# A change to a kernel

A Trainium2 kernel in raw Bass. Each change is traced through the code before it is run; then its result is given, and at the end why.

## The inputs

From the reference program:

~~~python
kernel_name = 'mk_adaln_d1_jaxref_r4_e0b12a'
_drawn_inputs = setup_inputs
def setup_inputs(seed: int=0):
    np.random.seed(seed)
    _w = jnp.asarray
    def _L0_attn_setup():
        import jax, jax.numpy as jnp
        import numpy as np
        key = jax.random.key(seed)
        k1, k2, k3 = jax.random.split(key, 3)
        N, S, D = (8, 512, 256)
        x = jax.random.normal(k1, (N, S, D), dtype=jnp.float32)
        std = np.sqrt(2.0 / D).astype(np.float32)
        w_lhs = jax.random.normal(k2, (1, 1, D), dtype=jnp.float32) * std
        w_rhs = jax.random.normal(k3, (1, 1, D), dtype=jnp.float32) * std
        return {'x': x, 'w_lhs': w_lhs, 'w_rhs': w_rhs}
    _L0_attn_in = _L0_attn_setup()
    def _L0_ffn_setup():
        import jax, jax.numpy as jnp
        import numpy as np
        HIDDEN = 256
        INTER = 1024
        key = jax.random.key(seed)
        k1, k2, k3, k4, k5 = jax.random.split(key, 5)
        hidden_states = jax.random.normal(k1, (4, 512, HIDDEN), dtype=jnp.float32)
        W1 = jax.random.normal(k2, (HIDDEN, INTER), dtype=jnp.float32) * (1.0 / np.sqrt(HIDDEN))
        b1 = jax.random.normal(k3, (INTER,), dtype=jnp.float32) * 0.02
        W2 = jax.random.normal(k4, (INTER, HIDDEN), dtype=jnp.float32) * (1.0 / np.sqrt(INTER))
        b2 = jax.random.normal(k5, (HIDDEN,), dtype=jnp.float32) * 0.02
        return {'hidden_states': hidden_states, 'W1': W1, 'b1': b1, 'W2': W2, 'b2': b2}
    _L0_ffn_in = _L0_ffn_setup()
    _L0_c = _w((lambda *s: np.random.randn(*s).astype(np.float32) * 0.05)(8, 256))
    _L0_wmod = _w((lambda *s: np.random.randn(*s).astype(np.float32) * 0.05)(256, 6 * 256) * 256 ** (-0.5))
    _d = {'L0_attn_x': _L0_attn_in['x'], 'L0_attn_w_lhs': _L0_attn_in['w_lhs'], 'L0_attn_w_rhs': _L0_attn_in['w_rhs'], 'L0_ffn_W1': _L0_ffn_in['W1'], 'L0_ffn_b1': _L0_ffn_in['b1'], 'L0_ffn_W2': _L0_ffn_in['W2'], 'L0_ffn_b2': _L0_ffn_in['b2'], 'L0_c': _L0_c, 'L0_wmod': _L0_wmod}
    _x0 = _d['L0_attn_x']
    _d['L0_attn_x'] = jax.random.normal(jax.random.fold_in(jax.random.key(seed), 1), (8, 1024, 256), dtype=_x0.dtype)
    del _x0
    return _d
def setup_inputs(seed=0):
    import zlib
    import numpy as np
    out = dict(_drawn_inputs(seed))
    spreads = {}
    factors = {'L0_attn_w_lhs': 8.0, 'L0_attn_w_rhs': 8.0, 'L0_ffn_b1': 8.0, 'L0_ffn_b2': 8.0}
    for name, (base, spread) in spreads.items():
        noise = np.random.default_rng([zlib.crc32(name.encode()), seed]).standard_normal(out[name].shape)
        drawn = base * np.exp(spread * noise) if base else spread * noise
        out[name] = jnp.asarray(drawn.astype(out[name].dtype))
    for name, factor in factors.items():
        out[name] = (out[name] * factor).astype(out[name].dtype)
    return out
~~~

## The kernel

This version passes the check below. Parts that the changes do not touch are left out, as marked.

~~~python
from contextlib import ExitStack
import concourse.bass as bass
from concourse import mybir
F32 = mybir.dt.float32
F32R = mybir.dt.float32r
ALU = mybir.AluOpType
ACT = mybir.ActivationFunctionType
P = 128
EPS = 1e-5
STEPS = {
    "pe": """
        F.0- F.1- SC.0 SC.1 SC.2 T2.1- SC.3 SC.4 F.2- SC.5 F.3- F.4- G.0- G.1- SC.6 SC.7 G.2- F.5- G.3- MB.0
# ... lines 13 to 24 left out
    """,
    "pool": """
        N2.1- F.0- F.1- F.2- F.3- XC.0 XC.1 XC.2 F.4- XC.3 F.5- F.6- L1.0+ F.7- F.8- N1.0+ F.9- F.10- F.11-
        F.12- L1.1+ N1.1+ L2.0 F.13- N2.0 F.14- F.15- L2.1
    """,
# ... lines 30 to 63 stand in the diff
    def __init__(self, orders, which, col_base, feature_base):
        suffixes = {"-": "prev", "+": "next"}
        self.steps = {}
        for engine, order in orders.items():
            self.steps[engine] = []
# ... lines 69 to 72 left out
        self.has = which
# ... lines 74 to 86 left out
    def add(name, which, col_base, feature_base, steps=STEPS):
# ... lines 88 to 96 left out
def block_kernel(nc, x, w_lhs, w_rhs, W1, b1, W2, b2, cT, wmod, out):
    NB, ROWS, D = x.shape
    FF = W1.shape[1]
    T = ROWS // P
    DK = D // P
    FT = FF // P
    HR = ROWS // 2
    HT = T // 2
    RING = 3
    VW = D + 2
# ... lines 107 to 110 left out
    PH = phases(NB)
    x_rows = x.rearrange("b (h t p) d -> b h p t d", p=P, h=2)
    out_rows = out.rearrange("b (h t p) d -> b h p t d", p=P, h=2)
    mod_rows = nc.dram_tensor("mod_rows", [NB, 4, D], F32, kind="Internal").ap()
    with ExitStack() as ctx:
        sb = lambda name, shape, dt=F32: ctx.enter_context(nc.sbuf_tensor(name, shape, dt))
        psum = lambda name, shape: ctx.enter_context(nc.psum_tensor(name, shape, F32))
        sem = lambda name: ctx.enter_context(nc.semaphore(name))
        ident = sb("ident", [P, P])
        W1hi, W1lo = sb("W1hi", [P, DK, FF], F32R), sb("W1lo", [P, DK, FF], F32R)
        W2hi, W2lo = sb("W2hi", [P, FT, D], F32R), sb("W2lo", [P, FT, D], F32R)
        b1T, b2T = sb("b1T", [P, FT]), sb("b2T", [P, DK])
# ... lines 123 to 133 stand in the diff
        ln1, ln2 = sb("ln1", [P, HT, D]), sb("ln2", [P, HT, D])
        featT = sb("featT", [P, DK, HR])
        hid = sb("hid", [P, 2, HR])
        hid_hi, hid_lo = sb("hid_hi", [P, RING, HR], F32R), sb("hid_lo", [P, RING, HR], F32R)
        h2hi, h2lo = sb("h2hi", [P, DK, ROWS], F32R), sb("h2lo", [P, DK, ROWS], F32R)
        stats, stats1 = sb("stats", [P, HT, 6]), sb("stats1", [P, HT, 6])
        mv1, nm1, rs1 = sb("mv1", [P, T, 2]), sb("nm1", [P, T]), sb("rs1", [P, T])
        mv2, nm2, rs2 = sb("mv2", [P, T, 2]), sb("nm2", [P, T]), sb("rs2", [P, T])
        var_eps, half_power = sb("var_eps", [P, HT]), sb("half_power", [P, HT])
        row_max = sb("row_max", [P, T])
# ... lines 144 to 151 stand in the diff
        sig1 = hid[:, 1, 64:64 + DK * NB].rearrange("p (k b) -> p k b", b=NB)
        sig2 = hid[:, 1, 128:128 + DK * NB].rearrange("p (k b) -> p k b", b=NB)
        signs = hid[:, 1, 256:256 + 2 * DK * NB].rearrange("p (m k b) -> p m k b", m=2, k=DK)
        mags = hid[:, 1, 320:320 + 2 * DK * NB].rearrange("p (m k b) -> p m k b", m=2, k=DK)
        row_cols = hid[:, 0, 256:256 + NB * 4 * DK]
        by_batch = hid[0:NB * 4 * DK, 0, 384:384 + P]
        score = [psum("score0", [P, ROWS]), psum("score1", [P, ROWS])]
        col = [psum("col0", [P, HR]), psum("col1", [P, HR])]
        acc = psum("acc", [P, 2, 2, D])
        mod_a_ps = score[1][:, 0:2 * DK * NB]
# ... lines 162 to 167 stand in the diff
        mods_stored = sem("mods_stored")
        ln1_in = sem("ln1_in")
        x_in = [sem("x_in0"), sem("x_in1")]
        attn_mod_in, gb_b2_in, gb_in = sem("attn_mod_in"), sem("gb_b2_in"), sem("gb_in")
        stored = [sem("stored0"), sem("stored1")]
        passed = sem("passed")
        const_ready, pool_const = sem("const_ready"), sem("pool_const")
        silu_step, sig_step = sem("silu_step"), sem("sig_step")
        modT_mm, mod_mm, mod_step = sem("modT_mm"), sem("mod_mm"), sem("mod_step")
        row_cols_ready = sem("row_cols_ready")
        modT_ready, mods_ready = sem("modT_ready"), sem("mods_ready")
        w_hi_ready, w_ready = sem("w_hi_ready"), sem("w_ready")
# ... lines 180 to 186 stand in the diff
        ln1_stats, ln1_mv, ln1_eps, ln1_rstd, ln1_done = sem("ln1_stats"), sem("ln1_mv"), sem("ln1_eps"), sem("ln1_rstd"), sem("ln1_done")
        ln2_eps, ln2_rstd, ln2_done = sem("ln2_eps"), sem("ln2_rstd"), sem("ln2_done")
        v_ln, v_hi, v_done = sem("v_ln"), sem("v_hi"), sem("v_done")
        col_done, col_read = sem("col_done"), sem("col_read")
        mod_a_ready, mod_b_ready = sem("mod_a_ready"), sem("mod_b_ready")
        feat_hi, feat_done = sem("feat_hi"), sem("feat_done")
        hid_hi_done, hid_lo_done = sem("hid_hi_done"), sem("hid_lo_done")
        acc_first_done, acc_done, acc_mul, out_done = sem("acc_first_done"), sem("acc_done"), sem("acc_mul"), sem("out_done")
        def wait(eng, semaphore, value):
            if not (isinstance(value, int) and value <= 0):
                eng.wait_ge(semaphore, value)
        def wait_apart(eng, semaphore, value):
            eng.wait_ge(semaphore, value)
            eng.sem_inc(passed, 1)
# ... lines 201 to 207 left out
        block = ctx.enter_context(nc.Block())
        @block.sync
        def _(sp):
            sp.sem_inc(stored[1], 16)
            wmod_rows = wmod.rearrange("(k p) n -> p k n", p=P)
# ... lines 213 to 226 stand in the diff
            def part(b, ph):
                f = b - 1
                if "this" in ph.has:
                    wait(sp, av_read, T * b)
                    sp.dma_start(attn_mod[:].rearrange("p a d -> p (a d)"),
                                 mod_rows[b, 0:2, :].rearrange("a d -> (a d)").partition_broadcast(P)).then_inc(attn_mod_in, 16)
                if "prev" in ph.has:
                    sp.dma_start(gb_all[:], mod_rows[f, 2, :].partition_broadcast(P)).then_inc(gb_in, 16)
                if "this" in ph.has:
                    if ph is not PH["first"]:
# ... lines 237 to 244 stand in the diff
                    sp.dma_start(out_rows[f, 0], x_mlp[:, 0:HT, :]).then_inc(stored[0], 16)
                if "next" in ph.has:
                    sp.wait_ge(col_done, ph.col_base(b) + ph.jobs(COL_JOBS, ("TH", 0)) + DK)
                    sp.dma_start(ln1[:], x_rows[b + 1, 1]).then_inc(ln1_in, 16)
                    sp.wait_ge(xg_done, T // 2 * b + 2)
                    sp.dma_start(x_cur[:, 0:HT, :], x_rows[b + 1, 0]).then_inc(x_in[0], 16)
# ... lines 251 to 263 left out
        def _(pe):
# ... lines 265 to 267 left out
            def modulation_by_feature(parts, modT):
                for n, m in enumerate(parts):
                    for k in range(DK):
                        for kk in range(DK):
                            last = nc.tensor.matmul(modT[:, (n * DK + k) * NB:(n * DK + k + 1) * NB],
# ... lines 273 to 290 stand in the diff
                def second_layer(i):
                    slot, it = i % RING, i % FT
                    pe.wait_ge(hid_hi_done, NF * f + i + 1)
                    if i == 0:
# ... lines 295 to 297 left out
                    for tiles in [range(HT)] if it < FT - 1 else [range(0, 2), range(2, HT)]:
# ... lines 299 to 304 left out
                        for t in tiles:
                            o, lo = acc[:, t // 2, t % 2, :], hid_lo[:, slot, t * P:(t + 1) * P]
                            last = nc.tensor.matmul(o, lo, W2hi[:, it, :], start=False, stop=(it == FT - 1), skip_group_check=True)
                        if tiles[-1] == 1:
                            last.then_inc(acc_first_done, 1)
                    last.then_inc(acc_done, 1)
                for kind, n in ph.steps["pe"]:
# ... lines 312 to 320 stand in the diff
                            pe.wait_ge(sub_done, T * b)
                        else:
                            pe.wait_ge(scores_read, T * b + n - 1)
                        at = first_col[n]
                        for lo_col in range(0, ROWS, HR):
                            start_col = max(at, lo_col)
# ... lines 327 to 337 stand in the diff
                        for i in range(at // P):
                            if i == at // P - 1:
                                pe.wait_ge(scores_read, T * b + i + 1)
                            last = nc.tensor.transpose(score[n % 2][:, i * P:(i + 1) * P], S[:, i, n * P:(n + 1) * P], ident[:])
                        last.then_inc(scores_done, 1)
                    elif kind == "F":
                        half, it = n // FT, n % FT
                        if it == 0:
                            pe.wait_ge(feat_done, features + DK * half)
                        pe.wait_ge(col_read, c - 1)
                        tile, cols = slice(it * P, (it + 1) * P), slice(half * HR, (half + 1) * HR)
                        for kk in range(DK):
                            nc.tensor.matmul(col[cb][:], W1hi[:, kk, tile], h2hi[:, kk, cols], start=(kk == 0), stop=False)
                            nc.tensor.matmul(col[cb][:], W1hi[:, kk, tile], h2lo[:, kk, cols], start=False, stop=False)
                            last = nc.tensor.matmul(col[cb][:], W1lo[:, kk, tile], h2hi[:, kk, cols], start=False, stop=(kk == DK - 1))
# ... lines 353 to 358 stand in the diff
                    elif kind == "MD":
                        pe.wait_ge(row_cols_ready, 1)
# ... lines 361 to 370 stand in the diff
                        for kk in range(DK):
                            wait(pe, col_read, c + kk - 1)
                            for t in range(HT):
                                last = nc.tensor.transpose(col[(cb + kk) % 2][:, t * P:(t + 1) * P], ln[:, t, kk * P:(kk + 1) * P], ident[:])
                            last.then_inc(col_done, 1)
                    elif kind == "MB":
                        if ph is PH["first"]:
                            pe.wait_ge(w_ready, 2)
                        pe.wait_ge(scores_read, T * b + T)
                        for j in range(T):
                            last = nc.tensor.transpose(max_ps[:, j * P:(j + 1) * P], row_max[:, j:j + 1].broadcast_to([P, P]), ident[:])
# ... lines 382 to 397 stand in the diff
            over_batches(pe, part)
        @block.scalar
        def _(act):
            act.wait_ge(c_in, 16)
            nc.scalar.activation(sig, cT_sb, ACT.Exp, scale=-1.0).then_inc(sig_step, 1)
            def part(b, ph):
                f = b - 1
                column, features = ph.col_base(b), ph.feature_base(b)
                for kind, n in ph.steps["act"]:
# ... lines 407 to 409 left out
                    if kind == "F":
# ... lines 411 to 413 left out
                        nc.scalar.activation(hid[:, n % 2, :], col[cb][:], ACT.Relu, bias=b1T[:, n % FT:n % FT + 1]).then_inc(col_read, 1)
                        act.wait_ge(col_read, c + 1)
                        if n >= RING:
                            act.wait_ge(acc_done, NF * f + n - RING + 1)
                        nc.scalar.activation(hid_hi[:, n % RING, :], hid[:, n % 2, :], ACT.Copy).then_inc(hid_hi_done, 1)
                    elif kind in ("TH", "T2"):
# ... lines 420 to 426 stand in the diff
                        for kk in range(DK):
                            act.wait_ge(col_done, c + kk + 1)
                            wait(act, feat_done, q + kk - 1)
                            nc.scalar.activation(featT[:, kk, :], col[(cb + kk) % 2][:], ACT.Identity,
# ... lines 431 to 458 stand in the diff
                        act.wait_ge(sub_done, T * b + n + 1)
# ... lines 460 to 466 stand in the diff
        def _(dve):
            V_ = nc.vector
            V_.memset(half_power[:], -0.5).then_inc(const_ready, 1)
            V_.memset(V[:, :, D:D + 1].bitcast(F32), 1.0)
            V_.memset(V[:, :, D + 1:VW].bitcast(F32), 0.0)
            V_.memset(V[:, :, VW + D:VW + D + 1].bitcast(F32), 1.0)
            V_.memset(V[:, :, VW + D + 1:2 * VW].bitcast(F32), 0.0)
            def silu():
                dve.wait_ge(sig_step, 1)
                V_.tensor_scalar(sig1, sig, 1.0, None, ALU.add).then_inc(sig_step, 1)
                dve.wait_ge(sig_step, 2)
                V_.reciprocal(sig2, sig1).then_inc(sig_step, 1)
                dve.wait_ge(sig_step, 3)
                V_.tensor_tensor(siluT, cT_sb, sig2, ALU.mult).then_inc(silu_step, 1)
            def modulation_by_feature(first, modT):
                modT = modT.rearrange("p (n b) -> p b n", b=NB)
                for n in range(2):
                    V_.tensor_scalar(mod_cols[:, :, (first + n) * DK:(first + n + 1) * DK], modT[:, :, n * DK:(n + 1) * DK],
                                     1.0 - n, None, ALU.add).then_inc(modT_ready, 1)
# ... lines 486 to 503 left out
            def normalise(out_tiles, in_tiles, nm, rs, h, rstd_done, count, done):
                wait_apart(dve, rstd_done, count)
                for t in range(HT):
                    i = h * HT + t
                    last = V_.tensor_scalar(out_tiles[:, t, :], in_tiles[:, t, :], nm[:, i:i + 1], rs[:, i:i + 1], ALU.add, ALU.mult)
                last.then_inc(done, 1)
            def part(b, ph):
                f = b - 1
                features = ph.feature_base(b)
                for kind, n in ph.steps["dve"]:
                    q = features + ph.jobs(FEATURE_JOBS, (kind, n))
# ... lines 515 to 522 stand in the diff
                    elif kind == "SB":
                        tile = S[:, :, n * P:(n + 1) * P]
                        if n % HT == 0:
                            dve.wait_ge(max_done, 2 * b + n // HT + 1)
# ... lines 527 to 533 stand in the diff
                        e, product = T * b + n + 1, av_ps[n % 2][:, 0:D]
                        dve.wait_ge(av_done, e)
                        V_.reciprocal(inv_sum[:], av_ps[n % 2][:, D:D + 1]).then_inc(inv_ready, 1)
                        dve.wait_ge(inv_ready, e)
                        if n == 0:
                            dve.wait_ge(attn_mod_in, 16 * (b + 1))
                        V_.scalar_tensor_tensor(product, product, inv_sum[:], attn_mod[:, 0, :], ALU.mult, ALU.mult).then_inc(av_scaled, 1)
# ... lines 541 to 554 left out
                    elif kind == "L1":
# ... lines 556 to 559 left out
                        else:
                            dve.wait_ge(ln1_in, 16 * (2 * b + n + 1))
                        for t in range(HT):
                            source = x_cur[:, n * HT + t, :] if ph is PH["before"] else ln1[:, t, :]
                            V_.bn_stats(stats1[:, t, :], source).then_inc(ln1_stats, 1)
                        for t in range(HT):
                            wait_apart(dve, ln1_stats, e + t + 1)
# ... lines 567 to 578 stand in the diff
                        for kk in range(DK):
                            dve.wait_ge(feat_hi, q + kk + 1)
# ... lines 581 to 588 stand in the diff
                                V_.tensor_tensor(h2lo[:, kk, cols], featT[:, kk, :], h2hi[:, kk, cols].bitcast(F32),
                                                 ALU.subtract).then_inc(feat_done, 1)
                    elif kind == "OUT":
                        if n == 0:
                            dve.wait_ge(gb_in, 16 * b)
                            dve.wait_ge(xg_done, T // 2 * b)
                        for a in range(2):
                            if a == 0:
                                dve.wait_ge(acc_first_done, 2 * f + n + 1)
                            else:
                                dve.wait_ge(acc_done, NF * f + FT * (n + 1))
                            V_.tensor_tensor(acc[:, a, :, :], acc[:, a, :, :], gb_all[:].unsqueeze(1).broadcast_to([P, 2, D]),
                                             ALU.mult).then_inc(acc_mul, 1)
                            tiles = slice(n * HT + 2 * a, n * HT + 2 * a + 2)
# ... lines 603 to 621 stand in the diff
                    elif kind == "XG":
                        batch = b if n < 2 else f
                        if n in (0, 2):
                            wait(dve, stored[n // 2], 16 * batch if n == 0 else 32 * batch + 16)
                            dve.wait_ge(gb_b2_in, 16 * (batch + 1))
                        V_.tensor_tensor(x_mlp[:, 2 * n:2 * n + 2, :], x_cur[:, 2 * n:2 * n + 2, :],
                                        gb_b2[:].unsqueeze(1).broadcast_to([P, 2, D]), ALU.add).then_inc(xg_done, 1)
            over_batches(dve, part)
        @block.gpsimd
        def _(pool):
# ... lines 632 to 643 left out
            def normalise(out_tiles, in_tiles, nm, rs, h, rstd_done, count, done):
                wait_apart(pool, rstd_done, count)
                for t in range(HT):
                    i = h * HT + t
                    last = G.tensor_scalar(out_tiles[:, t, :], in_tiles[:, t, :], nm[:, i:i + 1], rs[:, i:i + 1], ALU.add, ALU.mult)
                last.then_inc(done, 1)
            def part(b, ph):
                f = b - 1
                for kind, n in ph.steps["pool"]:
                    if kind == "F":
                        pool.wait_ge(hid_hi_done, NF * f + n + 1)
                        G.tensor_tensor(hid_lo[:, n % RING, :], hid[:, n % 2, :], hid_hi[:, n % RING, :].bitcast(F32),
                                        ALU.subtract).then_inc(hid_lo_done, 1)
                    elif kind == "L1":
                        wait_apart(pool, ln1_mv, HT * (2 * b + 3 + n))
                        statistics(mv1, nm1, rs1, n, ln1_eps, ln1_rstd, 2 * b + 3 + n)
# ... lines 660 to 682 stand in the diff
                    elif kind == "VL":
                        pool.wait_ge(x_in[n], 16 * (b + 1))
# ... lines 685 to 691 stand in the diff
                    elif kind == "XC":
# ... lines 693 to 704 stand in the diff
    import concourse.bacc as bacc
    from concourse.bass_utils import run_bass_kernel_spmd
    def by_feature(v):
        return np.ascontiguousarray(np.asarray(v).reshape(-1, P).T)
# ... lines 709 to 725 left out
~~~

## The check

Each version is built for the chip and then run in the instruction-level simulator with its race detector on. The run must end, and the outputs must be finite and agree with the reference within bounds. A version can fail by a data race, a semaphore race, a deadlock, NaN or inf, wrong values, a read of memory that it has not written, or a refusal by the build. The simulator fills memory that was never written with NaN and refuses most reads of bytes that still belong to an earlier tile.

## Change 1, to the kernel above

~~~diff
--- before.py
+++ after.py
@@ -30,34 +30,32 @@
 }
 BEFORE_STEPS = {
     "pe": """
-        TH.0+ TH.1+
+        MA.0+ T0.0+ SA.0+ T0.1+
     """,
     "act": """
-        L1.0+ TH.0+ TH.1+
+        MA.0+ T0.0+ T0.1+
     """,
     "dve": """
-        L1.0+ SI.0+ L1.1+ MA.0+ N1.1+ TH.0+ TH.1+
+        SI.0+ L1.0+ L1.1+ T0.0+ N0.1+ T0.1+
     """,
     "pool": """
-        L1.0+ N1.0+ L1.1+ TH.0+ TH.1+
+        L1.0+ N0.0+ L1.1+
     """,
 }
 FIRST_STEPS = {
     "pe": """
-        SC.0 SC.1 SC.2 MF.0 SC.3 MD.0 SC.4 SC.5 SC.6 SC.7 MB.0 AV.0 AV.1 TH.0+ AV.2 AV.3 AV.4 TH.1+
+        MF.0 SC.0 SC.1 SC.2 MD.0 SC.3 SC.4 SC.5 SC.6 SC.7 MB.0 TH.0+ AV.0 AV.1 AV.2 AV.3 TH.1+ AV.4
         AV.5 T2.0 AV.6 AV.7
     """,
     "act": """
-        WS.0 V.0 V.1 EX.0 SM.0 EX.1 SM.1 EX.2 EX.3 EX.4 SM.2 SM.3 L1.0+ SM.4 EX.5 EX.6 MC.0 SM.5 EX.7 TH.0+
-        SM.6 TH.1+ SM.7 T2.0
+        WS.0 L1.0+ EX.0 EX.1 EX.2 TH.0+ EX.3 MC.0 EX.4 EX.5 TH.1+ EX.6 EX.7 T2.0
     """,
     "dve": """
-        SC.0 SC.1 SC.2 V.0 MF.0 SC.3 GA.0 SC.4 SC.5 SC.6 SC.7 V.1 SB.0 SB.1 SB.2 SB.3 SB.4 L1.0+ SB.5
-        AV.0 SB.6 SB.7 AV.1 AV.2 L1.1+ AV.3 TH.0+ SM.5 AV.4 TH.1+ AV.5 T2.0 AV.6 AV.7 XG.0 XG.1
+        MF.0 SC.0 SC.1 SC.2 GA.0 SC.3 SC.4 L1.0+ SC.5 SC.6 SC.7 SB.0 SB.1 SB.2 TH.0+ SB.3 AV.0 L1.1+ SB.4
+        AV.1 SB.5 AV.2 SB.6 AV.3 SB.7 TH.1+ AV.4 AV.5 T2.0 AV.6 AV.7 XG.0 XG.1
     """,
     "pool": """
-        VL.0 WS.0 VL.1 XC.0 XC.1 XC.2 XC.3 SM.0 SM.1 L1.0+ N1.0+ SM.2 SM.3 SM.4 L1.1+ N1.1+ L2.0 N2.0 SM.6
-        SM.7 L2.1
+        WS.0 L1.0+ N1.0+ XC.0 XC.1 XC.2 XC.3 L1.1+ N1.1+ L2.0 N2.0 L2.1
     """,
 }
 class Phase:
@@ -123,11 +121,18 @@
         wl, wr = sb("wl", [P, DK]), sb("wr", [P, DK])
         mod_cols = sb("mod_cols", [P, NB, 4 * DK])
         mod_a, mod_b = sb("mod_a", [P, 2 * DK]), sb("mod_b", [P, 2 * DK])
+        mod_l, mod_r = sb("mod_l", [P, 2 * DK]), sb("mod_r", [P, 2 * DK])
         attn_mod, gb_b2, gb_all = sb("attn_mod", [P, 2, D]), sb("gb_b2", [P, D]), sb("gb_all", [P, D])
         S = sb("S", [P, T, ROWS])
+        with nc.sbuf_tensor("W1_sb", [P, DK, FF], F32) as W1_sb, nc.sbuf_tensor("W2_sb", [P, FT, D], F32) as W2_sb:
+            pass
         Phi, Plo = sb("Phi", [P, RING, T, P], F32R), sb("Plo", [P, RING, T, P], F32R)
+        with nc.sbuf_tensor("L_first", [P, DK, ROWS], F32) as L_first, nc.sbuf_tensor("R_first", [P, DK, ROWS], F32) as R_first:
+            pass
         Lhi, Llo = sb("Lhi", [P, DK, ROWS], F32R), sb("Llo", [P, DK, ROWS], F32R)
         Rhi, Rlo = sb("Rhi", [P, DK, ROWS], F32R), sb("Rlo", [P, DK, ROWS], F32R)
+        with nc.sbuf_tensor("V_unsplit", [P, T, 2 * VW], F32) as V_unsplit:
+            V_first = V_unsplit[:, :, VW:2 * VW]
         V = sb("V", [P, T, 2 * VW], F32R)
         x_cur = sb("x_cur", [P, T, D])
         x_mlp = sb("x_mlp", [P, T, D])
@@ -144,8 +149,6 @@
         inv_sum = sb("inv_sum", [P, 1])
         wmod_a = S[:, 7, :].rearrange("p (k n) -> p k n", k=DK)
         wmod_b = x_mlp[:].rearrange("p (k m) d -> p k (m d)", k=DK)
-        W1_sb = S[:, 3:5, :]
-        W2_sb = S[:, 5:7, :].rearrange("p a (i d) -> p (a i) d", d=D)
         cT_sb = hid[:, 0, 0:DK * NB].rearrange("p (k b) -> p k b", b=NB)
         siluT = hid[:, 0, 64:64 + DK * NB].rearrange("p (k b) -> p k b", b=NB)
         sig = hid[:, 1, 0:DK * NB].rearrange("p (k b) -> p k b", b=NB)
@@ -162,6 +165,7 @@
         mod_b_ps = acc[:, 0, 0, 0:4 * DK * NB]
         by_batch_ps = acc[0:NB * 4 * DK, 1, 0, 0:P]
         max_ps = score[1]
+        featT_ps = [[acc[:, kk, :, :].rearrange("p a d -> p (a d)") for kk in range(DK)], [col[0][:], col[1][:]]]
         av_ps = [score[0][:, 0:VW], score[0][:, HR:HR + VW]]
         c_in, small_in = sem("c_in"), sem("small_in")
         wmod_a_in, wmod_b_in, w_in = sem("wmod_a_in"), sem("wmod_b_in"), sem("w_in")
@@ -180,7 +184,9 @@
         scores_done, scores_read = sem("scores_done"), sem("scores_read")
         max_done = sem("max_done")
         sub_done, exp_done, phi_done, plo_done = sem("sub_done"), sem("exp_done"), sem("phi_done"), sem("plo_done")
-        plo_pool_done, rhi_done = sem("plo_pool_done"), sem("rhi_done")
+        v_first = [sem("v_first0"), sem("v_first1")]
+        featT_done, l_ready, r_ready = sem("featT_done"), sem("l_ready"), sem("r_ready")
+        mod_l_ready, mod_r_ready = sem("mod_l_ready"), sem("mod_r_ready")
         av_done, av_read, inv_ready = sem("av_done"), sem("av_read"), sem("inv_ready")
         av_scaled, x2_stats, x2_mv = sem("av_scaled"), sem("x2_stats"), sem("x2_mv")
         xc_done, xg_done = sem("xc_done"), sem("xg_done")
@@ -213,14 +219,15 @@
             sp.dma_start(cT_sb, cT.rearrange("(k p) b -> p k b", p=P)).then_inc(c_in, 16)
             sp.dma_start(x_cur[:, 0:HT, :], x_rows[0, 0]).then_inc(x_in[0], 16)
             sp.dma_start(wmod_a, wmod_rows[:, :, 0:2 * D]).then_inc(wmod_a_in, 16)
+            sp.dma_start(x_cur[:, HT:T, :], x_rows[0, 1]).then_inc(x_in[1], 16)
             sp.dma_start(wl[:], w_lhs).then_inc(small_in, 16)
             sp.dma_start(wr[:], w_rhs).then_inc(small_in, 16)
-            sp.dma_start(x_cur[:, HT:T, :], x_rows[0, 1]).then_inc(x_in[1], 16)
             sp.dma_start(wmod_b, wmod_rows[:, :, 2 * D:6 * D]).then_inc(wmod_b_in, 16)
             sp.dma_start(b1T[:], b1).then_inc(small_in, 16)
             sp.dma_start(b2T[:], b2).then_inc(small_in, 16)
-            sp.dma_start(W1_sb, W1.rearrange("(k p) n -> p k n", p=P)).then_inc(w_in, 16)
-            sp.dma_start(W2_sb, W2.rearrange("(i p) d -> p i d", p=P)).then_inc(w_in, 16)
+            sp.dma_start(W1_sb[:], W1.rearrange("(k p) n -> p k n", p=P)).then_inc(w_in, 16)
+            sp.dma_start(W2_sb[:], W2.rearrange("(i p) d -> p i d", p=P)).then_inc(w_in, 16)
+            sp.dma_start(ln1[:], x_rows[1, 0]).then_inc(ln1_in, 16)
             sp.wait_ge(mods_ready, 1)
             sp.dma_start(mod_rows.rearrange("b a (k c) -> (b a k) c", c=P), by_batch).then_inc(mods_stored, 16)
             sp.wait_ge(mods_stored, 16)
@@ -237,8 +244,8 @@
                         sp.wait_ge(xg_done, T // 2 * b)
                         sp.dma_start(x_cur[:, HT:T, :], x_rows[b, 1]).then_inc(x_in[1], 16)
                     sp.dma_start(gb_b2[:], mod_rows[b, 3, :].partition_broadcast(P)).then_inc(gb_b2_in, 16)
-                if "next" in ph.has:
-                    sp.wait_ge(v_done, 2 * b + 2)
+                if "next" in ph.has and ph is not PH["first"]:
+                    sp.wait_ge(v_done, 2 * b)
                     sp.dma_start(ln1[:], x_rows[b + 1, 0]).then_inc(ln1_in, 16)
                 if "prev" in ph.has:
                     sp.wait_ge(out_done, 4 * f + 2)
@@ -273,18 +280,9 @@
                                                     wmod_part(kk, m, k * P, P), siluT[:, kk, :],
                                                     start=(kk == 0), stop=(kk == DK - 1))
                 last.then_inc(modT_mm, 1)
-            pe.wait_ge(silu_step, 1)
-            pe.wait_ge(wmod_a_in, 16)
-            modulation_by_feature((1, 0), mod_a_ps)
-            pool_lo = [n for kind, n in PH["first"].steps["pool"] if kind == "SM"]
-            dve_lo = [n for n in range(T) if n not in pool_lo]
-            def wait_lo(ph, b, n):
-                if ph is not PH["first"]:
-                    pe.wait_ge(plo_done, T * (b - 1) + len(dve_lo) + n + 1)
-                elif n in pool_lo:
-                    pe.wait_ge(plo_pool_done, pool_lo.index(n) + 1)
-                else:
-                    pe.wait_ge(plo_done, dve_lo.index(n) + 1)
+            def keep_busy(count):
+                for _ in range(count):
+                    nc.tensor.matmul(score[0][:, 0:P], ident[:], ident[:], start=True, stop=True)
             def part(b, ph):
                 f = b - 1
                 column, features = ph.col_base(b), ph.feature_base(b)
@@ -312,9 +310,12 @@
                     c = column + ph.jobs(COL_JOBS, (kind, n))
                     cb = ph.jobs(COL_JOBS, (kind, n)) % 2
                     if kind == "SC":
-                        if n == 0:
-                            pe.wait_ge(feat_done, features - DK if ph is PH["first"] else features)
-                            wait(pe, av_read, T * b)
+                        if ph is PH["first"] and n == 0:
+                            pe.wait_ge(l_ready, 2 * DK)
+                            pe.wait_ge(r_ready, 2 * DK)
+                        elif n == 0:
+                            pe.wait_ge(feat_done, features)
+                            pe.wait_ge(av_read, T * b)
                         elif ph is PH["first"] and n == 1:
                             pe.wait_ge(modT_ready, 2)
                         elif n == 1:
@@ -327,11 +328,14 @@
                             width = lo_col + HR - start_col
                             if width <= 0:
                                 continue
-                            if ph is PH["first"] and n == 0 and lo_col > 0:
-                                pe.wait_ge(feat_done, features)
+                            if ph is PH["first"] and n == 0 and lo_col == 0:
+                                continue
                             o = score[n % 2][:, start_col:lo_col + HR]
                             tile, cols = slice(n * P, (n + 1) * P), slice(start_col, lo_col + HR)
                             for kk in range(DK):
+                                if ph is PH["first"]:
+                                    last = nc.tensor.matmul(o, L_first[:, kk, tile], R_first[:, kk, cols], start=(kk == 0), stop=(kk == DK - 1))
+                                    continue
                                 nc.tensor.matmul(o, Lhi[:, kk, tile], Rhi[:, kk, cols], start=(kk == 0), stop=False)
                                 nc.tensor.matmul(o, Lhi[:, kk, tile], Rlo[:, kk, cols], start=False, stop=False)
                                 last = nc.tensor.matmul(o, Llo[:, kk, tile], Rhi[:, kk, cols], start=False, stop=(kk == DK - 1))
@@ -353,6 +357,26 @@
                         last.then_inc(col_done, 1)
                     elif kind == "G":
                         second_layer(n)
+                    elif kind == "MA":
+                        pe.wait_ge(pool_const, 2)
+                        keep_busy(12)
+                        pe.wait_ge(silu_step, 1)
+                        pe.wait_ge(wmod_a_in, 16)
+                        modulation_by_feature((1, 0), mod_a_ps)
+                        keep_busy(4)
+                    elif kind == "T0":
+                        pe.wait_ge(v_first[n], HT)
+                        for kk in range(DK):
+                            for t in range(HT):
+                                last = nc.tensor.transpose(featT_ps[n][kk][:, t * P:(t + 1) * P], V_first[:, n * HT + t, kk * P:(kk + 1) * P], ident[:])
+                            last.then_inc(featT_done, 1)
+                        if n == 0:
+                            keep_busy(6)
+                    elif kind == "SA":
+                        pe.wait_ge(l_ready, DK)
+                        pe.wait_ge(r_ready, DK)
+                        for kk in range(DK):
+                            nc.tensor.matmul(score[0][:, 0:HR], L_first[:, kk, 0:P], R_first[:, kk, 0:HR], start=(kk == 0), stop=(kk == DK - 1))
                     elif kind == "MF":
                         pe.wait_ge(wmod_b_in, 16)
                         modulation_by_feature((4, 3, 2, 5), mod_b_ps)
@@ -361,10 +385,8 @@
                         nc.tensor.transpose(by_batch_ps, row_cols, ident[:]).then_inc(mod_mm, 1)
                     elif kind in ("TH", "T2"):
                         if kind == "TH":
-                            pe.wait_ge(ln1_done, 2 * (b + 1) + n + 1)
-                            ln = ln2 if ph is PH["before"] and n == 1 else ln1
-                            if ph is PH["before"] and n == 0:
-                                pe.wait_ge(pool_const, 2)
+                            pe.wait_ge(ln1_done, 2 * b + n + 1)
+                            ln = ln1
                         else:
                             pe.wait_ge(ln2_done, 2 * (b if n == 0 else f) + n + 1)
                             ln = ln2
@@ -382,16 +404,22 @@
                             if j % HT == HT - 1:
                                 last.then_inc(max_done, 1)
                     elif kind == "AV":
-                        pe.wait_ge(phi_done, T * b + n + 1)
-                        if n == 0:
-                            pe.wait_ge(v_done, 2 * b + 2)
                         if n >= 2:
                             pe.wait_ge(av_read, T * b + n - 1)
                         slot, o = n % RING, av_ps[n % 2]
+                        if ph is PH["first"]:
+                            pe.wait_ge(exp_done, n + 1)
+                            for t in range(T):
+                                last = nc.tensor.matmul(o, S[:, t, n * P:(n + 1) * P], V_first[:, t, :], start=(t == 0), stop=(t == T - 1))
+                            last.then_inc(av_done, 1)
+                            continue
+                        pe.wait_ge(phi_done, T * (b - 1) + n + 1)
+                        if n == 0:
+                            pe.wait_ge(v_done, 2 * b)
                         for t in range(T):
                             nc.tensor.matmul(o, Phi[:, slot, t, :], V[:, t, 0:VW], start=(t == 0), stop=False)
                             nc.tensor.matmul(o[:, 0:D], Phi[:, slot, t, :], V[:, t, VW:VW + D], start=False, stop=False)
-                        wait_lo(ph, b, n)
+                        pe.wait_ge(plo_done, T * (b - 1) + n + 1)
                         for t in range(T):
                             last = nc.tensor.matmul(o, Plo[:, slot, t, :], V[:, t, VW:2 * VW], start=False, stop=(t == T - 1))
                         last.then_inc(av_done, 1)
@@ -420,7 +448,7 @@
                         half = n
                         mod = mod_a if kind == "TH" else mod_b
                         if kind == "TH":
-                            act.wait_ge(mod_a_ready, b + 2)
+                            act.wait_ge(mod_a_ready, b + 1)
                         else:
                             act.wait_ge(mod_b_ready, (b if n == 0 else f) + 1)
                         cols = slice(half * HR, (half + 1) * HR)
@@ -431,28 +459,42 @@
                                                  scale=mod[:, kk:kk + 1], bias=mod[:, DK + kk:DK + kk + 1]).then_inc(col_read, 1)
                             act.wait_ge(col_read, c + kk + 1)
                             if kind == "TH":
-                                last = nc.scalar.activation(Lhi[:, kk, cols], featT[:, kk, :], ACT.Copy, scale=wl[:, kk:kk + 1])
-                                if ph is not PH["before"]:
-                                    last = nc.scalar.activation(Rhi[:, kk, cols], featT[:, kk, :], ACT.Copy, scale=wr[:, kk:kk + 1])
-                                last.then_inc(feat_hi, 1)
+                                nc.scalar.activation(Lhi[:, kk, cols], featT[:, kk, :], ACT.Copy, scale=wl[:, kk:kk + 1])
+                                nc.scalar.activation(Rhi[:, kk, cols], featT[:, kk, :], ACT.Copy, scale=wr[:, kk:kk + 1]).then_inc(feat_hi, 1)
                             else:
                                 nc.scalar.activation(h2hi[:, kk, cols], featT[:, kk, :], ACT.Copy).then_inc(feat_hi, 1)
                     elif kind == "WS":
                         act.wait_ge(w_in, 32)
-                        nc.scalar.activation(W1hi[:], W1_sb, ACT.Copy).then_inc(w_hi_ready, 1)
-                        nc.scalar.activation(W2hi[:], W2_sb, ACT.Copy).then_inc(w_hi_ready, 1)
+                        nc.scalar.activation(W1hi[:], W1_sb[:], ACT.Copy).then_inc(w_hi_ready, 1)
+                        nc.scalar.activation(W2hi[:], W2_sb[:], ACT.Copy).then_inc(w_hi_ready, 1)
                     elif kind == "L1" and n == 0:
-                        if ph is PH["before"]:
-                            act.wait_ge(modT_ready, 2)
-                            act.wait_ge(small_in, 64)
                         nc.scalar.activation(mod_a[:], mod_cols[:, b + 1, 0:2 * DK], ACT.Copy).then_inc(mod_a_ready, 1)
+                    elif kind == "MA":
+                        act.wait_ge(modT_mm, 1)
+                        modT = mod_a_ps.rearrange("p (n b) -> p b n", b=NB)
+                        nc.scalar.activation(mod_cols[:, :, 0:DK], modT[:, :, 0:DK], ACT.Identity, bias=1.0).then_inc(modT_ready, 1)
+                        nc.scalar.activation(mod_cols[:, :, DK:2 * DK], modT[:, :, DK:2 * DK], ACT.Copy).then_inc(modT_ready, 1)
+                        act.wait_ge(modT_ready, 2)
+                        act.wait_ge(small_in, 64)
+                        for kk in range(DK):
+                            nc.scalar.activation(mod_l[:, kk::DK], mod_cols[:, 0, kk:2 * DK:DK], ACT.Copy, scale=wl[:, kk:kk + 1]).then_inc(mod_l_ready, 1)
+                    elif kind == "T0":
+                        cols = slice(n * HR, (n + 1) * HR)
+                        if n == 0:
+                            act.wait_ge(mod_l_ready, DK)
+                        for kk in range(DK):
+                            act.wait_ge(featT_done, n * DK + kk + 1)
+                            if kk == 1:
+                                act.wait_ge(r_ready, n * DK + 1)
+                            nc.scalar.activation(L_first[:, kk, cols], featT_ps[n][kk], ACT.Identity,
+                                                 scale=mod_l[:, kk:kk + 1], bias=mod_l[:, DK + kk:DK + kk + 1]).then_inc(l_ready, 1)
                     elif kind == "MC":
                         if ph is PH["first"]:
                             act.wait_ge(modT_ready, 4)
                         nc.scalar.activation(mod_b[:], mod_cols[:, b, 2 * DK:4 * DK], ACT.Copy).then_inc(mod_b_ready, 1)
                     elif kind == "V":
-                        act.wait_ge(v_ln, HT * (2 * b + n + 1))
-                        wait(act, av_done, T * b)
+                        act.wait_ge(v_ln, HT * (2 * b + n - 1))
+                        act.wait_ge(av_done, T * b)
                         nc.scalar.activation(V[:, n * HT:(n + 1) * HT, VW:VW + D], ln1[:], ACT.Copy).then_inc(v_hi, 1)
                     elif kind == "EX":
                         tile = S[:, :, n * P:(n + 1) * P]
@@ -460,7 +502,7 @@
                         nc.scalar.activation(tile, tile, ACT.Exp).then_inc(exp_done, 1)
                     elif kind == "SM":
                         act.wait_ge(exp_done, T * b + n + 1)
-                        wait(act, av_done, T * b + max(n - RING + 1, 0))
+                        act.wait_ge(av_done, T * b + max(n - RING + 1, 0))
                         nc.scalar.activation(Phi[:, n % RING, :, :], S[:, :, n * P:(n + 1) * P], ACT.Copy).then_inc(phi_done, 1)
             over_batches(act, part)
         @block.vector
@@ -515,8 +557,6 @@
                     if kind == "SC":
                         if ph is PH["first"] and n == 7:
                             dve.wait_ge(modT_mm, 1)
-                        if ph is PH["first"] and n in (3, 5):
-                            dve.wait_ge(w_ready, 1 if n == 3 else 2)
                         dve.wait_ge(scores_done, T * b + n + 1)
                         V_.tensor_scalar(S[:, n, :], score[n % 2][:], 1.0, None, ALU.mult, ALU.max,
                                          accum_out=row_max[:, n:n + 1]).then_inc(scores_read, 1)
@@ -527,7 +567,7 @@
                         most = max_ps[:, n * P:(n + 1) * P].unsqueeze(1).broadcast_to([P, T, P])
                         V_.tensor_tensor(tile, tile, most, ALU.subtract).then_inc(sub_done, 1)
                     elif kind == "SM":
-                        dve.wait_ge(phi_done, T * b + n + 1)
+                        dve.wait_ge(phi_done, T * (b - 1) + n + 1)
                         V_.tensor_tensor(Plo[:, n % RING, :, :], S[:, :, n * P:(n + 1) * P],
                                          Phi[:, n % RING, :, :].bitcast(F32), ALU.subtract).then_inc(plo_done, 1)
                     elif kind == "AV":
@@ -567,12 +607,27 @@
                             V_.bn_aggr(mv1[:, n * HT + t, :], stats1[:, t, :]).then_inc(ln1_mv, 1)
                     elif kind == "SI":
                         silu()
-                    elif kind == "MA":
-                        dve.wait_ge(modT_mm, 1)
-                        modulation_by_feature(0, mod_a_ps)
+                    elif kind == "N0":
+                        dve.wait_ge(ln1_rstd, n + 1)
+                        for i in range(n * HT, (n + 1) * HT):
+                            V_.tensor_scalar(V_first[:, i, 0:D], x_cur[:, i, :], mv1[:, i, 0:1], rs1[:, i:i + 1], ALU.subtract, ALU.mult).then_inc(v_first[n], 1)
+                    elif kind == "T0":
+                        cols = slice(n * HR, (n + 1) * HR)
+                        if n == 0:
+                            dve.wait_ge(modT_ready, 2)
+                            dve.wait_ge(small_in, 64)
+                            V_.tensor_tensor(mod_r[:].rearrange("p (n k) -> p n k", k=DK), mod_cols[:, 0, 0:2 * DK].rearrange("p (n k) -> p n k", k=DK),
+                                             wr[:].unsqueeze(1).broadcast_to([P, 2, DK]), ALU.mult).then_inc(mod_r_ready, 1)
+                            dve.wait_ge(mod_r_ready, 1)
+                        for kk in (1, 0):
+                            dve.wait_ge(featT_done, n * DK + kk + 1)
+                            if kk == 0:
+                                dve.wait_ge(l_ready, n * DK + 1)
+                            V_.tensor_scalar(R_first[:, kk, cols], featT_ps[n][kk], mod_r[:, kk:kk + 1], mod_r[:, DK + kk:DK + kk + 1],
+                                             ALU.mult, ALU.add).then_inc(r_ready, 1)
                     elif kind == "V":
                         tiles = slice(n * HT, (n + 1) * HT)
-                        dve.wait_ge(v_hi, 2 * b + n + 1)
+                        dve.wait_ge(v_hi, 2 * b + n - 1)
                         V_.tensor_tensor(V[:, tiles, 0:D], ln1[:], V[:, tiles, VW:VW + D].bitcast(F32), ALU.subtract).then_inc(v_done, 1)
                     elif kind in ("TH", "T2"):
                         cols = slice(n * HR, (n + 1) * HR)
@@ -581,8 +636,6 @@
                             if kind == "TH":
                                 V_.scalar_tensor_tensor(Llo[:, kk, cols], featT[:, kk, :], wl[:, kk:kk + 1],
                                                         Lhi[:, kk, cols].bitcast(F32), ALU.mult, ALU.subtract)
-                                if ph is PH["before"]:
-                                    dve.wait_ge(rhi_done, n * DK + kk + 1)
                                 V_.scalar_tensor_tensor(Rlo[:, kk, cols], featT[:, kk, :], wr[:, kk:kk + 1],
                                                         Rhi[:, kk, cols].bitcast(F32), ALU.mult, ALU.subtract).then_inc(feat_done, 1)
                             else:
@@ -603,19 +656,13 @@
                             dve.wait_ge(acc_mul, 4 * f + 2 * n + a + 1)
                             V_.tensor_tensor(x_mlp[:, tiles, :], acc[:, a, :, :], x_mlp[:, tiles, :], ALU.add).then_inc(out_done, 1)
                     elif kind == "N1":
-                        if ph is PH["before"]:
-                            if n == 1:
-                                dve.wait_ge(ln1_done, 1)
-                            out_tiles, in_tiles = (ln1, ln2)[n], x_cur[:, n * HT:(n + 1) * HT, :]
-                        else:
-                            out_tiles = in_tiles = ln1
-                        normalise(out_tiles, in_tiles, nm1, rs1, n, ln1_rstd, 2 * b + 3 + n, ln1_done)
+                        normalise(ln1, ln1, nm1, rs1, n, ln1_rstd, 2 * b + 3 + n, ln1_done)
                     elif kind == "VL":
                         dve.wait_ge(x_in[n], 16 * (b + 1))
                         if n == 0:
                             wait_apart(dve, feat_done, ph.feature_base(b))
                         else:
-                            wait_apart(dve, v_done, 2 * b + 1)
+                            wait_apart(dve, v_done, 2 * b - 1)
                         for t in range(HT):
                             i = n * HT + t
                             V_.tensor_scalar(ln1[:, t, :], x_cur[:, i, :], nm1[:, i:i + 1], rs1[:, i:i + 1], ALU.add, ALU.mult).then_inc(v_ln, 1)
@@ -660,23 +707,16 @@
                     elif kind == "L2":
                         wait_apart(pool, x2_mv, T * b + HT * (n + 1))
                         statistics(mv2, nm2, rs2, n, ln2_eps, ln2_rstd, 2 * b + n + 1)
-                    elif kind == "TH":
-                        pool.wait_ge(small_in, 64)
-                        for kk in range(DK):
-                            pool.wait_ge(col_read, n * DK + kk + 1)
-                            G.tensor_scalar(Rhi[:, kk, n * HR:(n + 1) * HR], featT[:, kk, :], wr[:, kk:kk + 1], 0.0, ALU.mult, ALU.add).then_inc(rhi_done, 1)
+                    elif kind == "N0":
+                        pool.wait_ge(ln1_rstd, n + 1)
+                        for i in range(n * HT, (n + 1) * HT):
+                            G.tensor_scalar(V_first[:, i, 0:D], x_cur[:, i, :], mv1[:, i, 0:1], rs1[:, i:i + 1], ALU.subtract, ALU.mult).then_inc(v_first[n], 1)
                     elif kind == "WS":
-                        for i, (lo, hi, both) in enumerate(((W1lo, W1hi, W1_sb), (W2lo, W2hi, W2_sb))):
+                        for i, (lo, hi, both) in enumerate(((W1lo, W1hi, W1_sb[:]), (W2lo, W2hi, W2_sb[:]))):
                             pool.wait_ge(w_hi_ready, i + 1)
                             G.tensor_tensor(lo[:], both, hi[:].bitcast(F32), ALU.subtract).then_inc(w_ready, 1)
                     elif kind == "N1":
-                        if ph is PH["before"]:
-                            if n == 1:
-                                pool.wait_ge(ln1_done, 1)
-                            out_tiles, in_tiles = (ln1, ln2)[n], x_cur[:, n * HT:(n + 1) * HT, :]
-                        else:
-                            out_tiles = in_tiles = ln1
-                        normalise(out_tiles, in_tiles, nm1, rs1, n, ln1_rstd, 2 * b + 3 + n, ln1_done)
+                        normalise(ln1, ln1, nm1, rs1, n, ln1_rstd, 2 * b + 3 + n, ln1_done)
                     elif kind == "N2":
                         batch = b if n == 0 else f
                         normalise(ln2, x_cur[:, n * HT:(n + 1) * HT, :], nm2, rs2, n, ln2_rstd, 2 * batch + n + 1, ln2_done)
@@ -685,7 +725,7 @@
                         if n == 0:
                             wait_apart(pool, feat_done, ph.feature_base(b))
                         else:
-                            wait_apart(pool, v_done, 2 * b + 1)
+                            wait_apart(pool, v_done, 2 * b - 1)
                         for t in range(HT):
                             i = n * HT + t
                             G.tensor_scalar(ln1[:, t, :], x_cur[:, i, :], nm1[:, i:i + 1], rs1[:, i:i + 1], ALU.add, ALU.mult).then_inc(v_ln, 1)
@@ -693,12 +733,11 @@
                         if n == 0:
                             pool.wait_ge(attn_mod_in, 16 * (b + 1))
                         pair = x_cur[:, 2 * n:2 * n + 2, :]
-                        pool.wait_ge(v_ln, HT * (2 * b + n // 2 + 1))
+                        if ph is PH["first"]:
+                            pool.wait_ge(v_first[n // 2], HT)
+                        else:
+                            pool.wait_ge(v_ln, HT * (2 * b + n // 2 - 1))
                         G.tensor_tensor(pair, pair, attn_mod[:, 1:2, :].broadcast_to([P, 2, D]), ALU.add).then_inc(xc_done, 1)
-                    elif kind == "SM":
-                        pool.wait_ge(phi_done, T * b + n + 1)
-                        G.tensor_tensor(Plo[:, n % RING, :, :], S[:, :, n * P:(n + 1) * P],
-                                        Phi[:, n % RING, :, :].bitcast(F32), ALU.subtract).then_inc(plo_pool_done, 1)
             over_batches(pool, part)
 def kernel(L0_attn_x, L0_attn_w_lhs, L0_attn_w_rhs, L0_ffn_W1, L0_ffn_b1, L0_ffn_W2, L0_ffn_b2, L0_c, L0_wmod):
     import numpy as np
~~~

### Trace

1. The hunks, in order.
- Step lists: before gains T0, SA, N0, has MA on PE and ACT instead of DVE, and loses TH and N1; first loses V, VL, SM.
- New `mod_l`, `mod_r`; scoped `W1_sb`/`W2_sb`, `L_first`/`R_first`, `V_unsplit`, each freed just before `Phi`/`Plo`, `Lhi`..`Rlo`, `V`.
- The views of `W1_sb`, `W2_sb` in `S` go.
- `featT_ps`: `acc[:, kk]` for n=0, `col[0]`, `col[1]` for n=1.
- New semaphores `v_first`, `featT_done`, `l_ready`, `r_ready`, `mod_l_ready`, `mod_r_ready`.
- SP: load order, an early `ln1` load, `v_done` wait at `2 * b`.
- PE: `keep_busy` into `score[0][:, 0:P]`; first SC on `L_first`/`R_first`; MA, T0, SA; TH count; first AV on `S` and `V_first`; `phi_done`, `plo_done`, `v_done` counts.
- ACT: `mod_a_ready` count; TH writes `Rhi`; MA, T0; `v_ln` count.
- DVE: `w_ready` waits leave SC; N0, T0; counts; N1 simplified.
- Pool: TH and SM removed; N0; XC waits on `v_first`.

2. Aliasing. With DK=2, FF=1024, FT=8, T=8, VW=258: `W1_sb` plus `W2_sb` take 16384 bytes; `Phi` takes 12288, so the pair covers `Phi` and 4096 bytes of `Plo`. `L_first` and `R_first` take 8192 bytes each and cover `Lhi` and `Llo`. `V_unsplit` matches `V` at 16512 bytes. The printed allocations grow only by `mod_l` and `mod_r`, 32 bytes, so space is no concern.

3. Who writes `V_first` before its first read? `V_first = V_unsplit[:, :, VW:2 * VW]` is 258 columns wide. N0 writes `V_first[:, i, 0:D]` on pool for i=0..3 and on DVE for i=4..7: 256 columns. T0 reads `V_first[:, n * HT + t, kk * P:(kk + 1) * P]`, columns 0..255, behind `pe.wait_ge(v_first[n], HT)`; that read is covered. The first AV reads `V_first[:, t, :]`, all 258 columns. Columns 256 and 257 lie at row offsets VW+D and VW+D+1, and the only printed writers there are `V_.memset(V[:, :, VW + D:VW + D + 1].bitcast(F32), 1.0)` and `V_.memset(V[:, :, VW + D + 1:2 * VW].bitcast(F32), 0.0)`. These write under the name `V`, not `V_unsplit`. No printed line writes those two columns under `V_unsplit`. The check refuses most reads of bytes that belong to another tile, and AV.0, at t=0, reads bytes owned by `V`. Were the tensors not to overlap, the columns would be unwritten. Either way the read is faulty on every schedule.

4. The other aliased names. `W1_sb[:]` and `W2_sb[:]` are written by DMA and read by WS under the same names after `w_in` 32 and `w_hi_ready`. `L_first` is written by ACT T0 for both halves and both kk, four `l_ready` increments; `R_first` likewise by DVE. SA waits for 2 and 2 and reads columns 0:128 and 0:512, which n=0 wrote. SC.0 waits for 4 and 4. All are written under their own names.

5. Does `TH.0+` overwrite `L_first` too early? ACT writes `Lhi` after `col_done` from PE's TH.0+, which follows SC.7 and MB.0 on PE. The Trainium skill, "PSUM — Partial Sum Buffer", states that matmuls start and complete in program order, so every SC read is finished. DVE's `Llo` write sits behind `feat_hi`, later still.

6. PSUM banks in T0. ACT takes kk=0 then kk=1; DVE takes kk=1 then kk=0. For n=0: ACT reads `acc[:,0]` after `featT_done` 1, then `acc[:,1]` after `r_ready` 1; DVE reads `acc[:,1]` after `featT_done` 2, then `acc[:,0]` after `l_ready` 1. For n=1 the values are `r_ready` 3 and `l_ready` 3. The same PSUM page warns that two readers on one bank collide; these waits separate them, and neither first read needs the other, so no cycle forms. MF.0 writes `acc[:,0,0,...]` after SA, whose waits cover all n=0 reads. MD.0 writes `acc[:,1]` after SC.0.

7. `score` banks. `keep_busy` writes bank 0 of `score[0]` with `start=True`; SA then restarts columns 0:512, and no `keep_busy` follows it. SC.0 skips `lo_col == 0`, writes 512:1024 and increments `scores_done`, which by matmul order also covers SA. `mod_a_ps` in `score[1]` is read only by ACT MA; SC.1 waits on `modT_ready` 2. DVE's `mod_cols` read waits on the same value.

8. The early `ln1` load. In before nothing touches `ln1` now. The increment takes `ln1_in` to 16, and DVE L1.0+ with b=0 waits for 16. TH.0+ waits `ln1_done` 1, the first increment, from pool N1.0+. The second load waits on `col_done` through `col_base`, whose lines are left out.

9. Counts after dropping V, VL and SM from the first batch. At b=1: VL.0 raises `v_ln` to 4, ACT V.0 waits 4·(2−1)=4, V.1 waits 8; DVE V waits `v_hi` 1, 2; AV.0 waits `v_done` 2; VL.1 waits `v_done` 1; `phi_done` and `plo_done` run 1..8. At b=7: `v_ln` 52, 56 and `phi_done` 49..56, matching 6 earlier batches. ACT V waits `av_done` 8 before overwriting `V_first`. `mod_a_ready`: one increment per L1.0+ from b=0, wait b+1. The counts agree.

10. Removed waits. The `w_ready` waits in SC guarded `S[:, 3:7]`, no longer shared. `Phi` over `W1_sb`: SM at b=1 waits `av_done` 8, behind PE's MB.0 with `pe.wait_ge(w_ready, 2)`. `wmod_a` in `S[:, 7]` keeps `modT_mm` 1. In-place EX and SB on `S` at first AV: `exp_done` n+1 covers tile n; the next batch's SC.0 waits `av_read` 8. N0 reads `mv1` and `rs1` after `ln1_rstd`; the body of `statistics` is left out. ACT L1.0+ reads `mod_cols` after its own `modT_ready` 2 wait.

11. Operand legality. The new matmuls pair float32 with float32, at most 512 columns; AV writes 258. Pool N0 touches SBUF only. DVE T0 has one PSUM input with SBUF pointer scalars. On a memset through `bitcast(F32)` sharing bytes with a freed tensor, the Trainium skill does not say anything.

12. Weighing. The counts, bank handovers and reuse orders close. The fault of step 3 is certain: the first batch's AV.0 reads two columns of `V_unsplit` that only `V` wrote. A race report between N0 and the memsets is unlikely, as the bytes differ. The forecast is a refused read of another tile's bytes at the first AV matmul.

Verdict before the run: it reads memory that it has not written, or goes out of bounds (chance of passing: 20 in 100).

### Result

The version read memory that it had not written, or went out of bounds.

~~~text
RuntimeError: Attempt to read data for sbuf tensor V_unsplit (id: 34) accessed memory that's potentially conflicting with
  - V (line 114, 
~~~

## Trying a fix

Step 3 found this fault: the message's V_unsplit is behind V_first, and its V owns columns 256 and 257 through the opening memsets. Line 114 belongs to V; the text is cut there. V_first needs its own constants, and V needs its constants after the eighth AV.

~~~diff
--- before.py
+++ after.py
@@ -510,8 +510,6 @@
             V_ = nc.vector
             V_.memset(half_power[:], -0.5).then_inc(const_ready, 1)
-            V_.memset(V[:, :, D:D + 1].bitcast(F32), 1.0)
-            V_.memset(V[:, :, D + 1:VW].bitcast(F32), 0.0)
-            V_.memset(V[:, :, VW + D:VW + D + 1].bitcast(F32), 1.0)
-            V_.memset(V[:, :, VW + D + 1:2 * VW].bitcast(F32), 0.0)
+            V_.memset(V_first[:, :, D:D + 1], 1.0)
+            V_.memset(V_first[:, :, D + 1:VW], 0.0)
             def silu():
                 dve.wait_ge(sig_step, 1)
@@ -668,4 +666,9 @@
                             V_.tensor_scalar(ln1[:, t, :], x_cur[:, i, :], nm1[:, i:i + 1], rs1[:, i:i + 1], ALU.add, ALU.mult).then_inc(v_ln, 1)
                     elif kind == "XG":
+                        if ph is PH["first"] and n == 0:
+                            V_.memset(V[:, :, D:D + 1].bitcast(F32), 1.0)
+                            V_.memset(V[:, :, D + 1:VW].bitcast(F32), 0.0)
+                            V_.memset(V[:, :, VW + D:VW + D + 1].bitcast(F32), 1.0)
+                            V_.memset(V[:, :, VW + D + 1:2 * VW].bitcast(F32), 0.0)
                         batch = b if n < 2 else f
                         if n in (0, 2):
~~~

PE's T0.1 wait on v_first[1] follows DVE's new V_first memsets. DVE's XG.0 comes after its av_done 8 wait, so V's memsets cannot overtake the first batch's reads; v_done 2 orders them before the next AV.0. No count or space changes. A second fault in the left-out col_base or feature_base arithmetic is the main risk, but passing is likelier. Chance of passing: 82 in 100.

The patched version passed the check.

The pass confirms that every byte AV reads through `V_first` is now written under `V_unsplit`, and that the move to XG.0 is ordered well enough for the race detector; the patched version was not run on a chip. The patch removes the mismatch of names and keeps the whole change. If `V` and `V_unsplit` start at the same address, it only quiets the check: AV reads the same 1.0 and 0.0 from the same bytes with and without it. It puts four memsets before DVE's XG.0. No run shows that the two low-half memsets had to move. DVE's V branch, after its `v_hi` wait, was another place for V's constants.

## Why change 1 failed

The rule is the check's and shows in the message: most reads of bytes that belong to another tensor are refused. The message names no instruction; the reader is likely AV.0. In the original kernel the same memsets were safe because AV read those columns as `V`.

The repair corrects ownership, not values. Both tensors take 16512 bytes per partition, and if they start at the same address, as the allocation order suggests, those bytes already held 1.0 and 0.0. Likely only the checker objects there.

The trace in hindsight. Step 3 decided it, by counting the columns written under each name. 

The message settles the overlap of `V` and `V_unsplit`, which step 2 assumed and step 3 left open. The patched version leaves the lines of steps 4 to 10 unchanged, so the check accepts them. The trace named no second fault, and none appeared.

Several steps rested on left-out lines: step 7 on `first_col`, step 8 on `col_base`, step 9 on the steady step lists, and step 10 on `statistics`. Step 2 rested on a guess about where the allocator places a tensor after a freed one.

To carry over. When a change gives existing SBUF bytes a second tensor name through a freed allocation, compare the columns read under the new name with the columns written under that same name, including constant columns set by a memset at kernel start. Check the handover back to the old name in the same way.
